# A change to a kernel

A Trainium2 kernel in raw Bass. Each change is traced through the code before it is run; then its result is given, and at the end why.

## The inputs

From the reference program:

~~~python
kernel_name = 'mk_xattn_ffn_d1_seqx_r4_7d5f06'
~~~

The reference program's inputs, by name, type and shape:

~~~text
x: float32 [32, 256, 256]
ctx_1024: float32 [32, 256, 256]
mask_BxS2_bf0: bool [32, 256]
L0_xattn_Wq: float32 [256, 1024]
L0_xattn_Wk: float32 [256, 1024]
L0_xattn_Wv: float32 [256, 1024]
L0_xattn_Wo: float32 [1024, 256]
L0_xattn_bo: float32 [256]
L0_ffn_router_w: float32 [32, 256]
L0_ffn_router_b: float32 [32]
L0_ffn_weights1: float32 [32, 256, 64]
L0_ffn_bias1: float32 [32, 64]
L0_ffn_weights2: float32 [32, 64, 256]
L0_ffn_bias2: float32 [32, 256]
~~~

## The kernel

This version passes the check below. Parts that the changes do not touch are left out, as marked.

~~~python
import numpy as np
import concourse.bass as bass
import concourse.mybir as mybir
F32 = mybir.dt.float32
F32R = mybir.dt.float32r
BF16 = mybir.dt.bfloat16
I32 = mybir.dt.int32
U32 = mybir.dt.uint32
U8 = mybir.dt.uint8
ALU = mybir.AluOpType
ACT = mybir.ActivationFunctionType
AX = mybir.AxisListType
B, N, D, H, DH = 32, 256, 256, 16, 64
INNER = H * DH
E, FH_ = 32, 64
PAIRS = H // 2
STEPS = B * PAIRS
TOK = B * N
PAGE = 128
PAGES = (TOK - (E - 1) + PAGE - 1) // PAGE + (E - 1)
ROW = 260
C_MEAN, C_RSTD, C_ID, C_EXP = 256, 257, 258, 259
GRP = 5
NRT, NFW, NFX, NFO = 24, 3, 4, 8
NFH = 3
NGRP = PAGES // GRP
PRE0 = -(-(E + 1) // GRP)
ROUND = 1.5 * 2.0 ** 23 * PAGE
WARM = 15
PG = 15
FLT_MAX = float(np.finfo(np.float32).max)
EPS = 1e-5
ITEMS = [("v", 1, 0), ("xT", 0, 1), ("v", 2, 0), ("v", 3, 0), None, ("v", 0, 1), None, ("x2T", 0, -1)]
AHEAD = 3
SPLIT_ROWS = B - 2
K_LG = 16
SLOTS = 3
NXR = 3
FIRST, LAST = -13, STEPS + 20
def later(b):
    return 4 if b < SPLIT_ROWS - 1 else 2 if b < SPLIT_ROWS else 0
def items_of(i):
    row, k = i // PAIRS, i % PAIRS
    out = []
    if 0 <= i + AHEAD < STEPS:
        out.append(("qk", (i + AHEAD) // PAIRS, (i + AHEAD) % PAIRS))
    if i == -1:
        out.append(("v", 0, 0))
    elif ITEMS[k] and i != -3:
        kind, idx, ahead = ITEMS[k]
        out.append((kind, row + ahead, idx))
    out += [("lg", b, 0) for b in range(B) if i == PAIRS * b + K_LG + later(b)]
    return [it for it in out if 0 <= it[1] < B]
def attention_ffn_kernel(nc, x, ctx, mask, wq, wk, wv, wo, bo, rwt, rb, w1, w2, b1, out):
# ... lines 55 to 59 left out
    seq = {it: n for n, it in enumerate(order)}
    with ExitStack() as c:
        def sb(name, shape, dt=F32):
            return c.enter_context(nc.sbuf_tensor(name, shape, dt))
        def sem(name):
            return c.enter_context(nc.semaphore(name))
        pages = nc.dram_tensor("pages", [PAGES * PAGE, ROW], F32, kind="Internal").ap()
        pages_g = pages.rearrange("(g p) c -> p g c", p=128)
        with nc.sbuf_tensor("wqkv", [128, 6, 2, INNER], F32R) as WW:
            W = {n: [WW[:, 2 * k + part, :, :] for part in range(2)] for k, n in enumerate("qkv")}
        EW = sb("ew", [128, E, 2 * FH_ + D])
        WO = (sb("woh", [128, PAIRS, D], F32R), sb("wol", [128, PAIRS, D], F32R))
        RWT = sb("rwt", [128, 2, E])
        RB = sb("rb", [128, 2, E])
        BO = sb("bo", [128, 2, D])
# ... lines 75 to 82 left out
        X = sb("x", [128, 2, 2, D])
        CT = sb("ct", [128, 2, 2, N])
        XBO = sb("xbo", [128, 2, 2, D])
        XH = sb("xh", [128, 2, D])
        XT = (sb("xth", [128, 2, 2, N], F32R), sb("xtl", [128, 2, 2, N], F32R))
        CTT = (sb("ctth", [128, 2, 2, N], F32R), sb("cttl", [128, 2, 2, N], F32R))
        QK = sb("qk", [128, SLOTS, 4, N], F32R)
        HD = sb("hd", [128, SLOTS, 2, 3, N], F32R)
        KD = sb("kd", [128, SLOTS, N], F32R)
        V = sb("v", [128, 2, 2, INNER])
        PBT = sb("pbt", [128, 5, 2, 386])
        PB, PT = [PBT[:, n, :, :] for n in (0, 1, 4)], PBT[:, 2:4, :, :]
        OR = sb("or", [128, 2, 516])
        mean = sb("mean", [128, 128])
        OT = (sb("oth", [128, 4, N], F32R), sb("otl", [128, 4, N], F32R))
        MK = sb("mk", [128, 2, N], U8)
        MF = sb("mf", [128, N])
        M = sb("m", [128, 2, 384])
        DG = sb("dg", [128, 2, 128])
# ... lines 102 to 107 left out
        XR = sb("xr", [128, NXR, 2, ROW])
        XX = sb("xx", [128, 2, 2, D])
        XH2, X2T = XX[:, 0, :, :], XX[:, 1, :, :]
        LG = sb("lg", [128, 2, E])
        LS = sb("ls", [128, 2, E])
        X2P = sb("x2p", [128, 3, 2, N], BF16)
        RWP = sb("rwp", [128, 2, 3, E], BF16)
# ... lines 115 to 118 left out
        OH = sb("oh", [128, 2, E], BF16)
        RK = sb("rk", [128, 2, E])
# ... lines 121 to 134 left out
        def parts(a, n, count, at=0):
            return [a[:, at + j * n:at + (j + 1) * n] for j in range(count)]
        RT = parts(v_flat, ROW, 15) + parts(pbt_flat, ROW, NRT - 15)
        FX = parts(xx_flat, D, 4)
        FXT, FHT = parts(x_flat, D, 2), parts(x_flat, 128, NFH, 2 * D)
        FW = parts(ct_flat, 3 * FH_, NFW)
        B1 = xbo_flat[:, 0:E]
        FO = [MF[:, :], OR[:, 0, 0:D], DG[:, :, :].rearrange("p j n -> p (j n)")] + parts(M[:, :, :].rearrange("p j n -> p (j n)"), D, 3) + parts(XH[:, :, :].rearrange("p t d -> p (t d)"), D, 2)
        PIECES = [("q", 0, 128), ("k", 0, 128), ("q", 128, 512), ("k", 128, 512), ("v", 0, 512), ("q", 512, 1024), ("k", 512, 1024),
                  ("v", 512, 1024), ("o", 0, 4), ("o", 4, 8)]
        STG = [v_flat[:, 0:256], v_flat[:, 256:512], v_flat[:, 512:1280], v_flat[:, 1280:2048], pbt_flat[:, 0:1024], xr_flat[:, 0:1024],
               xx_flat[:, :], pbt_flat[:, 1544:2568], v_flat[:, 2048:3072], v_flat[:, 3072:4096]]
        def piece(k, part):
            n, c0, c1 = PIECES[k]
            if n == "o":
                return STG[k].rearrange("p (c n) -> p c n", n=D), WO[part][:, c0:c1, :]
            return STG[k].rearrange("p (c n) -> p c n", c=2), W[n][part][:, :, c0:c1]
        PS = c.enter_context(nc.psum_tensor("ps", [128, 8, 512], F32))
        B_S, B_PT, B_O, B_WO, B_IT = 0, 2, 4, 5, 6
        B_H, B_Y = 2, 4
        SCORES = ((B_S, 0, 0, 0), (B_S, 128, 1, 0), (B_S, N, 0, 1), (B_S + 1, 0, 1, 1))
        RKP = PS[:, B_O, 400:400 + 3 * E]
        l_w = [sem(f"l_w{k}") for k in range(len(PIECES))]
        l_qk = [sem(f"l_qk{j}") for j in range(SLOTS)]
        l_c = [sem(f"l_c{j}") for j in range(5)]
        l_x, l_ct, l_mk = ([sem(f"{n}{j}") for j in range(2)] for n in ("l_x", "l_ct", "l_mk"))
        l_pre = [sem(f"l_pre{k}") for k in range(NGRP - PRE0 + 1)]
        w_lo = [sem(f"w_lo{k}") for k in range(len(PIECES))]
        p_s, p_it, p_pt, p_pv, p_wo, p_rk = (sem(n) for n in ("p_s", "p_it", "p_pt", "p_pv", "p_wo", "p_rk"))
        a_w, a_ex, a_pt, a_oh, a_xt, a_ct, a_qk, a_v, a_x2t = (
            sem(n) for n in ("a_w", "a_ex", "a_pt", "a_oh", "a_xt", "a_ct", "a_qk", "a_v", "a_x2t"))
        (v_c, v_mx, v_rc, v_pn, v_xt, v_st, v_xh, v_dg, v_x2, v_s2, v_xh2, v_lg, v_oh, v_cn, v_pg, v_ad, v_t, v_ql, v_m8, v_mi, v_ex, v_ls) = (
            sem(n) for n in ("v_c", "v_mx", "v_rc", "v_pn", "v_xt", "v_st", "v_xh", "v_dg", "v_x2", "v_s2", "v_xh2",
                             "v_lg", "v_oh", "v_cn", "v_pg", "v_ad", "v_t", "v_ql", "v_m8", "v_mi", "v_ex", "v_ls"))
        g_c, g_rs, g_xb, g_m, g_r2, g_id, g_t, g_kd, g_ct, g_rw, g_p, g_fx, g_oh, g_ol = (
            sem(n) for n in ("g_c", "g_rs", "g_xb", "g_m", "g_r2", "g_id", "g_t", "g_kd", "g_ct", "g_rw", "g_p", "g_fx", "g_oh", "g_ol"))
        g_sc = [[sem(f"g_sc{j}{t}") for t in range(2)] for j in range(NXR)]
        f_rt = [sem(f"f_rt{j}") for j in range(NRT)]
        f_w = [sem(f"f_w{j}") for j in range(3)]
        f_o = [sem(f"f_o{j}") for j in range(NFO)]
        fv_x, fp_t, fa_t, fa_w, fp_h, fa_h, fp_y, fv_o, fv_1 = (
            sem(n) for n in ("fv_x", "fp_t", "fa_t", "fa_w", "fp_h", "fa_h", "fp_y", "fv_o", "fv_1"))
        def flat(a):
            return a.rearrange("p c n -> p (c n)")
        def bank_of(it):
            return B_IT + seq[it] % 2
        def step_of(b, k):
            return PAIRS * b + k + (later(b) if k >= K_LG else 0)
        def row_at(i, k):
            for b in range(B):
                if step_of(b, k) == i:
                    return b
        def first_row_of(g):
            return max(0, -(-(GRP * g - E) // 2))
        def fill_step(g):
            return 2 * g + 4 if g < PRE0 else PAIRS * first_row_of(g) + 8
        SPLITS = {-8: (0, 1), -7: (2,), -6: (3,), -2: (4,), -1: (5, 6), 0: (7,), 2: (8,), 4: (9,)}
        DVE_SPLITS = 5
        K_ST1, K_RS1, K_XH = -12, -9, -8
        K_LOAD, K_CT, K_M, K_DG, K_XB = -16, -8, -6, -1, -3
        K_X2, K_RS2, K_XH2, K_RK, K_PG, K_ADDR = 13, 13, 14, 20, 21, 26
        K_SPLIT = (15, 16, 17, 18, 18)
        block = c.enter_context(nc.Block())
        @block.sync
        def _(sp):
            def load_x(b):
                if b >= 2:
                    sp.wait_ge(v_xh, 2 * (b - 1))
                    sp.wait_ge(g_xb, b - 1)
                sp.dma_start(X[:, b % 2, :, :], x_v[b]).then_inc(l_x[b % 2], 16)
            def load_context(b):
                if b >= 2:
                    sp.wait_ge(g_ct, b - 1)
                sp.dma_start(CT[:, b % 2, :, :], c_v[b]).then_inc(l_ct[b % 2], 16)
            def load_mask(b):
                if b >= 2:
                    sp.wait_ge(g_m, 4 * (b - 1))
                sp.dma_start(MK[:, b % 2, :], mask[b].partition_broadcast(128)).then_inc(l_mk[b % 2], 16)
            def spread(i):
                j = i % SLOTS
                if i == 0:
                    sp.wait_ge(g_kd, 2)
                sp.wait_ge(v_ql, i + 1)
                if i >= SLOTS:
                    sp.wait_ge(p_s, 2 * (i - SLOTS + 1))
                for h in range(2):
                    own, other = slice(64 * h, 64 * h + 64), slice(64 - 64 * h, 128 - 64 * h)
                    sp.dma_start(HD[own, j, h, :, :].bitcast(F32), QK[own, j, 0:3, :].bitcast(F32)).then_inc(l_qk[j], 16)
                    sp.dma_start(HD[other, j, h, 0:2, :].bitcast(F32), QK[own, j, 3:0:-2, :].bitcast(F32)).then_inc(l_qk[j], 16)
                    sp.dma_start(KD[own, j, 128 * h:128 * h + 128].bitcast(F32), QK[own, j, 2, 0:128].bitcast(F32)).then_inc(l_qk[j], 16)
            def weights(k):
                n, c0, c1 = PIECES[k]
                src = {"q": wq, "k": wk, "v": wv, "o": wo}[n].rearrange("(c p) n -> p c n", p=128)
                sp.dma_start(piece(k, 0)[0], src[:, c0:c1, :] if n == "o" else src[:, :, c0:c1]).then_inc(l_w[k], 16)
            load_x(0)
            load_context(0)
# ... lines 231 to 242 left out
            weights(7)
            sp.wait_ge(g_c, 2)
            for i in range(FIRST, LAST):
                if 0 <= i + AHEAD < STEPS:
# ... lines 247 to 283 left out
        def _(pe):
# ... lines 285 to 304 left out
            def transpose_x(it):
                b, bank = it[1], PS[:, bank_of(it), :]
                bank_free(it)
                pe.wait_ge(v_xh, 2 * (b + 1))
                for ch in range(2):
                    for t in range(2):
                        ins = pe.transpose(bank[:, ch * 256 + t * 128:ch * 256 + t * 128 + 128],
                                           XH[:, t, ch * 128:ch * 128 + 128], ident[:, :])
                ins.then_inc(p_it, 1)
# ... lines 314 to 336 left out
            def values_of_context(it):
                _, b, idx = it
                j, t, half, bank = b % 2, idx % 2, idx // 2, PS[:, bank_of(it), :]
                bank_free(it)
                if b == 0 and idx in (0, 2):
                    pe.wait_ge(w_lo[4 if idx == 0 else 7], 1)
                for ch in range(2):
                    (ch_hi, ch_lo), cols = [a[:, j, ch, t * 128:t * 128 + 128] for a in CTT], slice(half * 512, half * 512 + 512)
                    pe.matmul(bank, ch_hi, W["v"][0][:, ch, cols], start=ch == 0, stop=False)
                    pe.matmul(bank, ch_hi, W["v"][1][:, ch, cols], start=False, stop=False)
                    ins = pe.matmul(bank, ch_lo, W["v"][0][:, ch, cols], start=False, stop=ch == 1)
                ins.then_inc(p_it, 1)
            def transpose_x2(it):
                b, bank = it[1], PS[:, bank_of(it), :]
                bank_free(it)
                pe.wait_ge(v_xh2, 2 * (b + 1))
                for ch in range(2):
                    for t in range(2):
                        ins = pe.transpose(bank[:, ch * 256 + t * 128:ch * 256 + t * 128 + 128],
                                           XH2[:, t, ch * 128:ch * 128 + 128], ident[:, :])
                ins.then_inc(p_it, 1)
# ... lines 358 to 380 left out
            def item(it):
                if it[0] == "qk":
                    queries_keys(it)
                elif it[0] == "v":
                    values_of_context(it)
                elif it[0] == "xT":
                    transpose_x(it)
                elif it[0] == "x2T":
                    transpose_x2(it)
                else:
                    route(it)
            def scores(i):
                j = i % SLOTS
                def second(h, dst):
                    pe.matmul(dst, HD[:, j, h, 0, 128:256], HD[:, j, h, 1, :], start=True, stop=False)
                    return pe.matmul(dst, HD[:, j, h, 0, 128:256], HD[:, j, h, 2, :], start=False, stop=True)
# ... lines 397 to 408 left out
            def transposes(i):
                pe.wait_ge(v_pn, 2 * i + 2)
                for h in range(2):
                    if i >= 1:
                        pe.wait_ge(a_pt, 2 * (i - 1) + h + 1)
                    for k in range(3):
                        ins = pe.transpose(PS[:, B_PT + h, k * 128 + k // 2:k * 128 + k // 2 + 128],
                                           PB[i % 3][:, h, k * 128:k * 128 + 128], ident[:, :])
                    ins.then_inc(p_pt, 1)
            def ranks_of(b):
                done = min(step_of(b, K_RK) - 2, STEPS)
                pe.wait_ge(v_oh, 2 * (b + 1))
                pe.wait_ge(a_oh, done)
                pe.matmul(RKP[:, 0:E], tri[:, :], OH[:, 0, :], start=True, stop=True)
                pe.matmul(RKP[:, E:2 * E], tri[:, :], OH[:, 1, :], start=True, stop=False)
                pe.matmul(RKP[:, E:2 * E], ones[:, :], OH[:, 0, :], start=False, stop=True)
                pe.matmul(RKP[:, 2 * E:3 * E], ones[:, :], OH[:, 0, :], start=True, stop=False)
                pe.matmul(RKP[:, 2 * E:3 * E], ones[:, :], OH[:, 1, :], start=False, stop=True).then_inc(p_rk, 1)
            def values(m):
                b, p = divmod(2 * m, PAIRS)
                j = b % 2
                if m >= 1:
                    pe.wait_ge(a_oh, 2 * m)
                pe.wait_ge(v_mx, 4 * min(2 * m + 4, STEPS))
                ranked = row_at(2 * m + 2, K_RK)
                if ranked is not None:
                    pe.wait_ge(v_cn, 2 * (ranked + 1))
                pe.wait_ge(a_pt, 4 * m + 4)
                if m == 0:
                    pe.wait_ge(v_c, 6)
                if p in (0, 4):
                    pe.wait_ge(a_v, 4 * b + (2 if p == 0 else 4))
                def product(step, h, k, bank, at, c0, c1, start, stop):
                    col = (2 * (p + step) + h) * 64
                    return pe.matmul(PS[64 * h:64 * h + 64, bank, at:at + c1 - c0], V[:, j, k, col:col + 64], PT[:, step, h, c0:c1],
                                     start=start, stop=stop)
# ... lines 445 to 450 left out
                for h in range(2):
                    product(1, h, 0, B_O, 257, 128, 257, True, False)
                for h in range(2):
                    ins = product(1, h, 1, B_O, 257, 257, 386, False, True)
                ins.then_inc(p_pv, 1)
            def project(i):
                b, p = divmod(i, PAIRS)
                if b == 0 and p in (0, 4):
                    pe.wait_ge(w_lo[8 + p // 4], 1)
                pe.wait_ge(g_oh, i + 1)
                pe.wait_ge(g_ol, i + 1)
                if p == 0 and b >= 1:
                    pe.wait_ge(v_x2, b)
                for t in range(2):
                    at = 128 * (t if i % 2 == 0 else 1 - t)
                    (oh, ol), (wh, wl) = [a[:, i % 4, at:at + 128] for a in OT], [w[:, p, :] for w in WO]
                    dst = PS[:, B_WO, t * D:t * D + D]
                    pe.matmul(dst, oh, wh, start=p == 0 and t == 0, stop=False, skip_group_check=True)
                    pe.matmul(dst, oh, wl, start=False, stop=False, skip_group_check=True)
                    ins = pe.matmul(dst, ol, wh, start=False, stop=p == PAIRS - 1, skip_group_check=True)
                ins.then_inc(p_wo, 1)
            def keep_warm(n):
                for _ in range(n):
                    pe.matmul(PS[:, B_S, :], XT[0][:, 0, 0, 0:128], XT[0][:, 0, :, :], start=True, stop=True)
            for i in range(FIRST, LAST):
                its = items_of(i)
                if i == STEPS + 3:
                    pe.wait_ge(v_mx, 4 * STEPS)
                    keep_warm(15)
                if i in (0, 1):
                    for it in its:
                        item(it)
                    its = []
                if 0 <= i < STEPS:
                    scores(i)
                if 0 <= i - 2 < STEPS:
                    transposes(i - 2)
                for it in its:
# ... lines 489 to 498 left out
            def f_expert(j):
                pe.wait_ge(f_rt[j % NRT], 16 * (j // NRT + 1))
                experts[j] = pe.value_load(RT[j % NRT][0:1, C_EXP:C_EXP + 1].bitcast(I32), min_val=0, max_val=E - 1)
            def f_transposes(j):
                pe.wait_ge(fv_x, j + 1)
                for ch in range(2):
                    ins = pe.transpose(PS[:, j % 2, ch * 128:ch * 128 + 128], FX[j % NFX][:, ch * 128:ch * 128 + 128], ident[:, :])
                ins.then_inc(fp_t, 1)
            def f_hidden(j):
                pe.wait_ge(fa_t, j + 1)
                pe.wait_ge(fa_w, j + 1)
                for ch in range(2):
                    ins = pe.matmul(PS[:, B_H + j % 2, 0:128], FW[j % NFW][:, ch * FH_:ch * FH_ + 2 * FH_],
                                    FXT[j % 2][:, ch * 128:ch * 128 + 128], start=ch == 0, stop=ch == 1)
                ins.then_inc(fp_h, 1)
            def f_out(j):
                if j == 0:
                    pe.wait_ge(f_w[1], 16)
                pe.wait_ge(fa_h, j + 1)
                if j >= 2:
                    pe.wait_ge(fv_o, j - 1)
                pe.matmul(PS[:, B_Y + j % 2, 0:D], FHT[j % NFH][0:FH_ + 1, :],
                          EW[0:FH_ + 1, bass.ds(experts[j], 1), 2 * FH_:].rearrange("p e n -> p (e n)"), start=True, stop=True).then_inc(fp_y, 1)
# ... lines 522 to 533 left out
        def _(act):
            def split(k):
                act.wait_ge(l_w[k], 16)
                src, hi = piece(k, 0)
                act.copy(hi, src).then_inc(a_w, 1)
# ... lines 539 to 565 left out
            def context_high(b):
                act.wait_ge(l_ct[b % 2], 16 * (b // 2 + 1))
                if b >= 2:
                    act.wait_ge(p_it, max(seq[("qk", b - 2, PAIRS - 1)], seq[("v", b - 2, 3)]) + 1)
                act.copy(flat(CTT[0][:, b % 2, :, :]), flat(CT[:, b % 2, :, :])).then_inc(a_ct, 1)
            def outputs(m):
                act.wait_ge(p_pv, m + 1)
                if m >= 2:
                    act.wait_ge(g_ol, 2 * m - 2)
                act.copy(OR[:, m % 2, 386:514], PS[:, B_S + 1, 256:384]).then_inc(a_oh, 1)
                act.copy(OR[:, m % 2, 0:386], PS[:, B_O, 0:386]).then_inc(a_oh, 1)
            def exponentials(i):
                if i >= 2:
                    act.wait_ge(v_rc, 2 * (i - 1))
                for n, (_bank, _at, h, qb) in enumerate(SCORES):
                    q, buf = 2 * h + qb, PB[i % 3][:, h, qb * 128:128 + 256 * qb]
                    act.wait_ge(v_mx, 4 * i + n + 1)
                    act.activation(buf, buf, ACT.Exp, bias=nm[:, i % 2, q:q + 1], scale=-1.0,
                                   accum_out=sm[:, i % 2, q:q + 1]).then_inc(a_ex, 1)
            def transposed(k):
                if k == 0:
                    act.wait_ge(w_lo[7], 1)
                for h in range(2):
                    act.wait_ge(p_pt, 2 * k + h + 1)
                    if h == 0 and k >= 2:
                        act.wait_ge(p_pv, k // 2)
                    act.copy(PT[:, k % 2, h, 0:385], PS[:, B_PT + h, 0:385]).then_inc(a_pt, 1)
# ... lines 593 to 612 left out
            def f_expert(j):
                act.wait_ge(f_rt[j % NRT], 16 * (j // NRT + 1))
                experts[j] = act.value_load(RT[j % NRT][0:1, C_EXP:C_EXP + 1].bitcast(I32), min_val=0, max_val=E - 1)
            def f_w1(j):
                if j == 0:
                    act.wait_ge(f_w[0], 16)
                if j >= NFW:
                    act.wait_ge(fp_h, j - NFW + 1)
                act.copy(FW[j % NFW][:, 0:2 * FH_], EW[:, bass.ds(experts[j], 1), 0:2 * FH_].rearrange("p e n -> p (e n)")).then_inc(fa_w, 1)
            def f_relu(j):
                if j == 0:
                    act.wait_ge(f_w[2], 16)
                act.wait_ge(fp_h, j + 1)
                if j >= NFH:
                    act.wait_ge(fp_y, j - NFH + 1)
                act.activation(FHT[j % NFH][0:FH_, :], PS[0:FH_, B_H + j % 2, 0:128], ACT.Relu, scale=1.0,
                               bias=B1[0:FH_, bass.ds(experts[j], 1)]).then_inc(fa_h, 1)
            def f_xt(j):
                act.wait_ge(fp_t, j + 1)
                if j >= 2:
                    act.wait_ge(fp_h, j - 1)
                act.copy(FXT[j % 2], PS[:, j % 2, 0:D]).then_inc(fa_t, 1)
            act.wait_ge(p_it, len(order))
            act.wait_ge(fv_1, NFH + NFW)
            for j in range(2):
# ... lines 638 to 645 left out
                    f_expert(j + 2)
                    f_w1(j + 2)
        @block.vector
        def _(dve):
            dve.memset(ones[:, :], 1.0).then_inc(v_c, 1)
            dve.memset(cnt[:, :, :], 0.0).then_inc(v_c, 1)
            dve.memset(incl[:, :, :], 0.0).then_inc(v_c, 1)
            dve.memset(PS[:, B_PT:B_PT + 2, 256:257], 0.0).then_inc(v_c, 1)
            dve.memset(dg4[:, :, :, 1:2], 0.0).then_inc(v_c, 1)
            def split_low(k):
                dve.wait_ge(a_w, k + 1)
                src, hi = piece(k, 0)
                dve.tensor_tensor(piece(k, 1)[1], src, hi.bitcast(F32), ALU.subtract).then_inc(w_lo[k], 1)
            def qk_low(it):
                i = PAIRS * it[1] + it[2]
                dve.wait_ge(a_qk, i + 1)
                dve.tensor_tensor(QK[:, i % SLOTS, 3:1:-1, :], PS[:, bank_of(it), :].rearrange("p (s n) -> p s n", s=2),
                                  QK[:, i % SLOTS, 0:2, :].bitcast(F32), ALU.subtract).then_inc(v_ql, 1)
            def x_low(it):
                b = it[1]
                hi, lo = [flat(t[:, b % 2, :, :]) for t in XT]
                dve.wait_ge(a_xt, b + 1)
                dve.tensor_tensor(lo, PS[:, bank_of(it), :], hi.bitcast(F32), ALU.subtract).then_inc(v_xt, 1)
            def stats1(b, t):
                if t == 0:
                    dve.wait_ge(l_x[b % 2], 16 * (b // 2 + 1))
                    if b >= 1:
                        dve.wait_ge(v_xh, 2 * b)
                dve.bn_stats(st1[:, t, :], X[:, b % 2, t, :]).then_inc(v_st, 1)
            def moments1(b):
                for t in range(2):
                    dve.wait_ge(v_st, 4 * b + t + 1)
                    dve.bn_aggr(mv1[:, t, :], st1[:, t, :]).then_inc(v_st, 1)
            def norm1(b):
                dve.wait_ge(g_rs, 2 * (b + 1))
                dve.wait_ge(v_st, 4 * (b + 1))
                if b >= 1:
                    dve.wait_ge(p_it, seq[("xT", b - 1, 0)] + 1)
                for t in range(2):
                    dve.tensor_scalar(XH[:, t, :], X[:, b % 2, t, :], mv1[:, t, 0:1], rs1[:, t:t + 1],
                                      ALU.subtract, ALU.mult).then_inc(v_xh, 1)
            def degenerate(b):
                j = b % 2
                dve.wait_ge(g_m, 4 * (b + 1))
                if b >= 2:
                    dve.wait_ge(g_fx, 2 * PAIRS * (b - 1))
                dve.tensor_tensor_scan(DG[:, j, :], MF[:, 0:128], MF[:, 0:128], 1.0, ALU.mult, ALU.min).then_inc(v_dg, 1)
                dve.tensor_reduce(dgr[:, :], M[:, j, 0:128], AX.X, ALU.max).then_inc(v_dg, 1)
                dve.wait_ge(v_dg, 3 * b + 2)
                dve.tensor_scalar(dg4[:, j, :, 0], dgr[:, 0:1].to_broadcast([128, 2]),
                                  -FLT_MAX, float(N - 128), ALU.is_equal, ALU.mult).then_inc(v_dg, 1)
            def masked(i):
                b = i // PAIRS
                if i == 0:
                    dve.wait_ge(w_lo[4], 1)
                if i >= 3:
                    dve.wait_ge(p_pt, 2 * (i - 2))
                for n, (bank, at, h, qb) in enumerate(SCORES):
                    q, s, width = 2 * h + qb, slice(qb * 128, 128 + 256 * qb), 128 + 128 * qb
                    if n in (0, 3):
                        dve.wait_ge(p_s, 2 * i + 1 + n // 3)
                    dve.tensor_tensor_reduce(out=PB[i % 3][:, h, s], in0=PS[:, bank, at:at + width], in1=M[:, b % 2, s], scale=-0.125,
                                             scalar=FLT_MAX, op0=ALU.add, op1=ALU.min, accum_out=nm[:, i % 2, q:q + 1]).then_inc(v_mx, 1)
            def normalise(i):
                b, j = i // PAIRS, i % 2
                dve.wait_ge(a_ex, 4 * i + 4)
                if i % PAIRS == 0:
                    dve.wait_ge(v_dg, 3 * (b + 1))
                dve.tensor_tensor(sd[:, j, :], sm[:, j, :], dg4[:, b % 2, :, :].rearrange("p h q -> p (h q)"), ALU.add).then_inc(v_rc, 1)
                dve.wait_ge(v_rc, 2 * i + 1)
                if i >= 2:
                    dve.wait_ge(v_pn, 2 * (i - 1))
                dve.reciprocal(rc[:, j, :], sd[:, j, :]).then_inc(v_rc, 1)
                dve.wait_ge(v_rc, 2 * i + 2)
                recs = rc[:, j, :].rearrange("p (h q) -> p h q", q=2)
                for qb in range(2):
                    buf = PB[i % 3][:, :, qb * 128:128 + 256 * qb]
                    dve.tensor_tensor(buf, buf, recs[:, :, qb:qb + 1].to_broadcast([128, 2, 128 + 128 * qb]), ALU.mult).then_inc(v_pn, 1)
            def residual(b):
                j = b % NXR
                dve.wait_ge(p_wo, PAIRS * (b + 1))
                dve.wait_ge(g_xb, b + 1)
                if b >= NXR:
                    dve.wait_ge(g_sc[j][0], 16 * (b // NXR))
                    dve.wait_ge(g_sc[j][1], 16 * (b // NXR))
                if b == 0:
                    dve.wait_ge(w_lo[5], 1)
                dve.tensor_tensor(XR[:, j, :, 0:D], PS[:, B_WO, :].rearrange("p (t d) -> p t d", t=2), XBO[:, b % 2, :, :],
                                  ALU.add).then_inc(v_x2, 1)
            def stats2(b):
                dve.wait_ge(v_x2, b + 1)
                for t in range(2):
                    dve.bn_stats(st2[:, t, :], XR[:, b % NXR, t, 0:D]).then_inc(v_s2, 1)
            def moments2(b):
                for t in range(2):
                    dve.wait_ge(v_s2, 4 * b + t + 1)
                    dve.bn_aggr(XR[:, b % NXR, t, C_MEAN:C_RSTD + 1], st2[:, t, :]).then_inc(v_s2, 1)
            def norm2(b):
                j = b % NXR
                dve.wait_ge(g_r2, 2 * (b + 1))
                dve.wait_ge(v_s2, 4 * (b + 1))
                if b == 0:
                    dve.wait_ge(w_lo[6], 1)
                else:
                    dve.wait_ge(p_it, seq[("x2T", b - 1, 0)] + 1)
                for t in range(2):
                    dve.tensor_scalar(XH2[:, t, :], XR[:, j, t, 0:D], XR[:, j, t, C_MEAN:C_MEAN + 1], XR[:, j, t, C_RSTD:C_RSTD + 1],
                                      ALU.subtract, ALU.mult).then_inc(v_xh2, 1)
            def logits(b):
                it = ("lg", b, 0)
                dve.wait_ge(p_it, seq[it] + 1)
                if b == 0:
                    dve.wait_ge(l_c[3], 16)
                    dve.wait_ge(l_c[4], 16)
                if b < SPLIT_ROWS:
                    dve.tensor_reduce(LS[:, :, :], PS[:, bank_of(it), 0:6 * E].rearrange("p (t c e) -> p t e c", t=2, c=3), AX.X,
                                      ALU.add).then_inc(v_ls, 1)
                    dve.wait_ge(v_ls, b + 1)
                    dve.tensor_tensor(LG[:, :, :], LS[:, :, :], RB[:, :, :], ALU.add).then_inc(v_lg, 1)
                else:
                    dve.tensor_tensor(LG[:, :, :], PS[:, bank_of(it), 0:2 * E].rearrange("p (t e) -> p t e", t=2), RB[:, :, :],
                                      ALU.add).then_inc(v_lg, 1)
            def greatest(b):
                dve.wait_ge(v_lg, b + 1)
                for t in range(2):
                    dve.max(mx8[:, t, :], LG[:, t, :]).then_inc(v_m8, 1)
            def expert(b):
                dve.wait_ge(v_m8, 2 * (b + 1))
                for t in range(2):
                    dve.max_index(ix8[:, t, :], mx8[:, t, :], LG[:, t, :]).then_inc(v_mi, 1)
            def expert_out(b):
                dve.wait_ge(v_mi, 2 * (b + 1))
                if b >= 1:
                    dve.wait_ge(v_oh, 2 * b)
                dve.tensor_copy(ixf[:, :], ix8[:, :, 0]).then_inc(v_ex, 1)
                dve.tensor_copy(XR[:, b % NXR, :, C_EXP].bitcast(I32), ix8[:, :, 0]).then_inc(v_ex, 1)
            def one_hot(b):
                dve.wait_ge(v_ex, 2 * (b + 1))
                if b >= 1:
                    dve.wait_ge(v_ad, b)
                    dve.wait_ge(p_rk, b)
                for t in range(2):
                    dve.tensor_scalar(OH[:, t, :], iota[:, :], ixf[:, t:t + 1], None, ALU.is_equal).then_inc(v_oh, 1)
            def ranks(b):
                dve.wait_ge(p_rk, b + 1)
                if b >= 1:
                    dve.wait_ge(v_pg, PG * b)
                old, new = cnt[:, b % 2, :], cnt[:, (b + 1) % 2, :]
                dve.tensor_tensor(RK[:, :, :], RKP[:, 0:2 * E].rearrange("p (t e) -> p t e", t=2),
                                  old.unsqueeze(1).to_broadcast([128, 2, E]), ALU.add).then_inc(v_cn, 1)
                dve.tensor_tensor(new, RKP[:, 2 * E:3 * E], old, ALU.add).then_inc(v_cn, 1)
            def two(a):
                return a[:, :].unsqueeze(1).to_broadcast([128, 2, E])
            def new_rows(b):
                dve.wait_ge(v_cn, 2 * b + 2)
                dve.scalar_tensor_tensor(pg_d[:, :], cnt[:, (b + 1) % 2, :], (PAGE - 1) / 2, lim[:, :], ALU.add, ALU.subtract).then_inc(v_pg, 1)
                dve.tensor_tensor(pg_g[:, :, :], RK[:, :, :], two(lim), ALU.is_ge).then_inc(v_pg, 1)
                dve.tensor_tensor(pg_a0[:, :, :], RK[:, :, :], two(off), ALU.add).then_inc(v_pg, 1)
            def new_pages(b):
                dve.wait_ge(v_pg, PG * b + 1)
                dve.tensor_scalar(need_t[:, :], pg_d[:, :], ROUND, ROUND, ALU.add, ALU.subtract).then_inc(v_pg, 1)
            def hand_out(b):
                dve.wait_ge(v_pg, PG * b + 4)
                dve.tensor_tensor_scan(incl[:, b % 2, :], onesf[:, :], need_t[:, :], incl[:, (b + 1) % 2, E - 1:E], ALU.mult, ALU.add).then_inc(v_pg, 1)
                dve.tensor_tensor(pg_nl[:, :], need_t[:, :], lo[:, :], ALU.add).then_inc(v_pg, 1)
            def shift(b):
                dve.wait_ge(v_pg, PG * b + 6)
                dve.tensor_tensor(pg_D[:, :], incl[:, b % 2, :], pg_nl[:, :], ALU.subtract).then_inc(v_pg, 1)
            def moved(b):
                dve.wait_ge(v_pg, PG * b + 7)
                dve.tensor_tensor(pg_gd[:, :, :], pg_g[:, :, :], two(pg_D), ALU.mult).then_inc(v_pg, 1)
            def place(b):
                dve.wait_ge(v_pg, PG * b + 8)
                dve.tensor_tensor(pg_a[:, :, :], pg_a0[:, :, :], pg_gd[:, :, :], ALU.add).then_inc(v_pg, 1)
            def select(b):
                dve.wait_ge(v_pg, PG * b + 9)
                for t in range(2):
                    dve.tensor_tensor_reduce(out=pg_s[:, t, :], in0=OH[:, t, :], in1=pg_a[:, t, :], scale=1.0, scalar=0.0,
                                             op0=ALU.mult, op1=ALU.add, accum_out=adr[:, t:t + 1]).then_inc(v_pg, 1)
            def addresses(b):
                dve.wait_ge(v_pg, PG * b + 11)
                if b >= 2:
                    dve.wait_ge(g_sc[(b - 2) % NXR][0], 16 * ((b - 2) // NXR + 1))
                    dve.wait_ge(g_sc[(b - 2) % NXR][1], 16 * ((b - 2) // NXR + 1))
                dve.tensor_copy(adri[:, b % 2, :], adr[:, :]).then_inc(v_ad, 1)
                dve.scalar_tensor_tensor(pg_nD[:, :], need_t[:, :], 0.0, pg_D[:, :], ALU.is_gt, ALU.mult).then_inc(v_pg, 1)
                dve.tensor_tensor(lim[:, :], lim[:, :], need_t[:, :], ALU.add).then_inc(v_pg, 1)
            def update(b):
                dve.wait_ge(v_pg, PG * b + 12)
                dve.tensor_tensor(off[:, :], off[:, :], pg_nD[:, :], ALU.add).then_inc(v_pg, 1)
                dve.tensor_tensor(lo[:, :], pg_nl[:, :], pg_nD[:, :], ALU.add).then_inc(v_pg, 1)
            dve.wait_ge(g_c, 13)
            dve.wait_ge(v_c, 5)
            for i in range(FIRST, LAST):
                its = items_of(i)
                for k in SPLITS.get(i, ()):
                    if k < DVE_SPLITS:
                        split_low(k)
                if i == 0:
                    qk_low(its[0])
                    its = []
                if i == 1:
                    dve.wait_ge(w_lo[7], 1)
                    dve.memset(PT[:, :, :, 385:386], 1.0 / N).then_inc(v_c, 1)
                if (b := row_at(i, K_PG)) is not None:
                    ranks(b)
                if 0 <= i < STEPS:
                    masked(i)
                if 0 <= i - 1 < STEPS:
                    normalise(i - 1)
                if (b := row_at(i, K_ST1 + 2)) is not None:
                    moments1(b)
                if (b := row_at(i, K_XH)) is not None:
                    norm1(b)
                if (b := row_at(i, K_DG)) is not None:
                    degenerate(b)
                if (b := row_at(i, K_X2)) is not None:
                    residual(b)
                    stats2(b)
                    moments2(b)
                if (b := row_at(i, K_XH2)) is not None:
                    norm2(b)
# ... lines 868 to 904 left out
            def f_norm(j):
                dve.wait_ge(f_rt[j % NRT], 16 * (j // NRT + 1))
                if j >= NFX:
                    dve.wait_ge(fp_t, j - NFX + 1)
                r = RT[j % NRT]
                dve.tensor_scalar(FX[j % NFX], r[:, 0:D], r[:, C_MEAN:C_MEAN + 1], r[:, C_RSTD:C_RSTD + 1],
                                  ALU.subtract, ALU.mult).then_inc(fv_x, 1)
            def f_final(j):
                dve.wait_ge(fp_y, j + 1)
                if j >= NFO:
                    dve.wait_ge(f_o[j % NFO], 16 * (j // NFO))
                dve.scalar_tensor_tensor(FO[j % NFO], PS[:, B_Y + j % 2, 0:D], 0.0, RT[j % NRT][:, 0:D],
                                         ALU.max, ALU.add).then_inc(fv_o, 1)
# ... lines 918 to 928 left out
        def _(gp):
# ... lines 930 to 947 left out
            def split_low(k):
                gp.wait_ge(a_w, k + 1)
                src, hi = piece(k, 0)
                gp.tensor_tensor(piece(k, 1)[1], src, hi.bitcast(F32), ALU.subtract).then_inc(w_lo[k], 1)
            def rstd1(b):
                gp.wait_ge(v_st, 4 * (b + 1))
                if b >= 1:
                    gp.wait_ge(v_xh, 2 * b)
                gp.tensor_scalar(ve1[:, :], mv1[:, :, 1], EPS, None, ALU.add).then_inc(g_t, 1)
                gp.wait_ge(g_t, b + 1)
                gp.tensor_tensor(rs1[:, :], ve1[:, :], mhalf[:, :], ALU.pow).then_inc(g_rs, 2)
                gp.wait_ge(g_rs, 2 * (b + 1))
            def context_low(b):
                hi, lo = [flat(t[:, b % 2, :, :]) for t in CTT]
                gp.wait_ge(a_ct, b + 1)
                gp.tensor_tensor(lo, flat(CT[:, b % 2, :, :]), hi.bitcast(F32), ALU.subtract).then_inc(g_ct, 1)
            def split_router():
                gp.wait_ge(l_c[2], 16)
                gp.tensor_copy(RWP[:, :, 0, :], RWT[:, :, :]).then_inc(g_rw, 1)
                gp.wait_ge(g_rw, 1)
                gp.tensor_tensor(rw_rest[:, :, :], RWT[:, :, :], RWP[:, :, 0, :], ALU.subtract).then_inc(g_rw, 1)
                gp.wait_ge(g_rw, 2)
                gp.tensor_copy(RWP[:, :, 1, :], rw_rest[:, :, :]).then_inc(g_rw, 1)
                gp.wait_ge(g_rw, 3)
                gp.tensor_tensor(rw_rest[:, :, :], rw_rest[:, :, :], RWP[:, :, 1, :], ALU.subtract).then_inc(g_rw, 1)
                gp.wait_ge(g_rw, 4)
                gp.tensor_copy(RWP[:, :, 2, :], rw_rest[:, :, :]).then_inc(g_rw, 1)
                gp.wait_ge(g_rw, 5)
            def split_x2(b, n):
                if n == 0:
                    gp.wait_ge(a_x2t, b + 1)
                    if b >= 1:
                        gp.wait_ge(p_it, seq[("lg", b - 1, 0)] + 1)
                else:
                    gp.wait_ge(g_p, 5 * b + n)
                x2, part = flat(X2T[:, :, :]), flat(X2P[:, n // 2, :, :])
                if n % 2:
                    gp.tensor_tensor(x2, x2, part, ALU.subtract).then_inc(g_p, 1)
                else:
                    gp.tensor_copy(part, x2).then_inc(g_p, 1)
            def x_bias(b):
                if b == 0:
                    gp.wait_ge(l_c[0], 16)
                    gp.wait_ge(l_c[1], 16)
                gp.wait_ge(l_x[b % 2], 16 * (b // 2 + 1))
                if b >= 2:
                    gp.wait_ge(v_x2, b - 1)
                gp.tensor_tensor(XBO[:, b % 2, :, :], X[:, b % 2, :, :], BO[:, :, :], ALU.add).then_inc(g_xb, 1)
# ... lines 996 to 1012 left out
            def rstd2(b):
                j = b % NXR
                gp.wait_ge(v_s2, 4 * (b + 1))
                gp.tensor_scalar(ve2[:, :], XR[:, j, :, C_RSTD], EPS, None, ALU.add).then_inc(g_r2, 1)
                gp.wait_ge(g_r2, 2 * b + 1)
                gp.tensor_tensor(XR[:, j, :, C_RSTD], ve2[:, :], mhalf[:, :], ALU.pow).then_inc(g_r2, 1)
                gp.iota(XR[:, j, :, C_ID].bitcast(I32), [[128, 2]], base=N * b, channel_multiplier=1).then_inc(g_id, 1)
            def dispatch(b):
                gp.wait_ge(v_ad, b + 1)
                gp.wait_ge(g_id, b + 1)
                if b == 0:
                    gp.wait_ge(l_pre[0], 16 * PRE0)
                for g in range(PRE0, NGRP):
                    if first_row_of(g) == b:
                        gp.wait_ge(l_pre[g - PRE0 + 1], 16)
                for t in range(2):
                    gp.indirect_dma_start(pages[:, :], bass.IndirectOffsetOnAxis(adri[:, b % 2, t:t + 1], 0), XR[:, b % NXR, t, :], None,
                                          bounds_check=PAGES * PAGE - 1, oob_is_err=False).then_inc(g_sc[b % NXR][t], 16)
            def out_split(k):
                raw, j = OR[:, k // 2 % 2, :], k // PAIRS % 2
                if k % 2:
                    first, means = raw[:, 386:514], raw[:, 385:386]
                    queries = raw[:, 257:515].rearrange("p (t n) -> p t n", n=129)[:, :, 0:128]
                else:
                    first, means = raw[:, 0:128], raw[:, 256:257]
                    queries = raw[:, 0:256].rearrange("p (t n) -> p t n", n=128)
                high, low = [o[:, k % 4, :].rearrange("p (t n) -> p t n", n=128) for o in OT]
                gp.wait_ge(a_oh, 2 * (k // 2) + 2)
                gp.tensor_tensor(mean[:, :], DG[:, j, :], means.to_broadcast([128, 128]), ALU.mult).then_inc(g_fx, 1)
                gp.wait_ge(g_fx, 2 * k + 1)
                gp.tensor_tensor(first, first, mean[:, :], ALU.add).then_inc(g_fx, 1)
                gp.wait_ge(g_fx, 2 * k + 2)
                if k >= 4:
                    gp.wait_ge(p_wo, k - 3)
                gp.tensor_copy(high, queries).then_inc(g_oh, 1)
                gp.wait_ge(g_oh, k + 1)
                gp.tensor_tensor(low, queries, high.bitcast(F32), ALU.subtract).then_inc(g_ol, 1)
            for i in range(FIRST, LAST):
                if 0 <= i - 4 < STEPS:
                    out_split(i - 4)
                if i == PAIRS:
                    split_router()
                if i == K_M:
                    gp.memset(HD[:, :, :, 2, :].bitcast(F32), 0.0).then_inc(g_kd, 1)
                    gp.memset(KD[:, :, :].bitcast(F32), 0.0).then_inc(g_kd, 1)
                for k in SPLITS.get(i, ()):
                    if k >= DVE_SPLITS:
                        split_low(k)
                if (b := row_at(i, K_RS1)) is not None:
                    rstd1(b)
                if (b := row_at(i, K_CT)) is not None:
                    context_low(b)
                if (b := row_at(i, K_M)) is not None:
                    mask_tile(b)
# ... lines 1067 to 1080 left out
_OUTS = [((B, N, D), "float32")]
def kernel(x, ctx_1024, mask_BxS2_bf0, L0_xattn_Wq, L0_xattn_Wk, L0_xattn_Wv, L0_xattn_Wo, L0_xattn_bo, L0_ffn_router_w,
# ... lines 1083 to 1094 left out
    for name, a in given.items():
        a = _np.ascontiguousarray(a)
        arrays[f"in_{name}_dram"] = a
        args.append(nc.dram_tensor(f"in_{name}_dram", a.shape, _mybir.dt.from_np(a.dtype), kind="ExternalInput").ap())
    for i, (shape, dtype) in enumerate(_OUTS):
        args.append(nc.dram_tensor(f"out_{i}_dram", shape, _mybir.dt.from_np(_np.dtype(dtype)), kind="ExternalOutput").ap())
# ... lines 1101 to 1104 left out
~~~

## The check

Each version is built for the chip and then run in the instruction-level simulator with its race detector on. The run must end, and the outputs must be finite and agree with the reference within bounds. A version can fail by a data race, a semaphore race, a deadlock, NaN or inf, wrong values, a read of memory that it has not written, or a refusal by the build. The simulator fills memory that was never written with NaN and refuses most reads of bytes that still belong to an earlier tile. The race detector takes semaphore waits and drains, with what follows from them, as order. Queue order serves between TensorE's matmuls and transposes, except in the row-tile case below; on another engine it does not order a compute instruction's write after an earlier compute instruction's read, whatever the distance. It also counts as data races, when nothing orders them, two engines on one PSUM bank and 32-partition quadrant, reads included; two matmuls from different row tiles of one tiling mode into one bank and quadrant; and two Pool instructions in which different Q7 cores both read or both write the same 16 partitions, the cores being counted from each operand's start partition. A wait on an engine's compute instruction covers its earlier compute instructions. Most reads of SBUF or PSUM bytes last written under another tensor's name are refused, padding included.

## Change 1, to the kernel above

~~~diff
--- before.py
+++ after.py
@@ -38,7 +38,7 @@
 NXR = 3
 FIRST, LAST = -13, STEPS + 20
 def later(b):
-    return 4 if b < SPLIT_ROWS - 1 else 2 if b < SPLIT_ROWS else 0
+    return 4 if b < SPLIT_ROWS else 2 if b < B - 1 else 0
 def items_of(i):
     row, k = i // PAIRS, i % PAIRS
     out = []
@@ -163,11 +163,11 @@
         p_s, p_it, p_pt, p_pv, p_wo, p_rk = (sem(n) for n in ("p_s", "p_it", "p_pt", "p_pv", "p_wo", "p_rk"))
         a_w, a_ex, a_pt, a_oh, a_xt, a_ct, a_qk, a_v, a_x2t = (
             sem(n) for n in ("a_w", "a_ex", "a_pt", "a_oh", "a_xt", "a_ct", "a_qk", "a_v", "a_x2t"))
-        (v_c, v_mx, v_rc, v_pn, v_xt, v_st, v_xh, v_dg, v_x2, v_s2, v_xh2, v_lg, v_oh, v_cn, v_pg, v_ad, v_t, v_ql, v_m8, v_mi, v_ex, v_ls) = (
+        (v_c, v_mx, v_rc, v_pn, v_xt, v_st, v_xh, v_dg, v_x2, v_s2, v_xh2, v_lg, v_oh, v_cn, v_pg, v_ad, v_t, v_ql, v_m8, v_mi, v_ex, v_ls, v_hd, v_of, v_oth, v_otl) = (
             sem(n) for n in ("v_c", "v_mx", "v_rc", "v_pn", "v_xt", "v_st", "v_xh", "v_dg", "v_x2", "v_s2", "v_xh2",
-                             "v_lg", "v_oh", "v_cn", "v_pg", "v_ad", "v_t", "v_ql", "v_m8", "v_mi", "v_ex", "v_ls"))
-        g_c, g_rs, g_xb, g_m, g_r2, g_id, g_t, g_kd, g_ct, g_rw, g_p, g_fx, g_oh, g_ol = (
-            sem(n) for n in ("g_c", "g_rs", "g_xb", "g_m", "g_r2", "g_id", "g_t", "g_kd", "g_ct", "g_rw", "g_p", "g_fx", "g_oh", "g_ol"))
+                             "v_lg", "v_oh", "v_cn", "v_pg", "v_ad", "v_t", "v_ql", "v_m8", "v_mi", "v_ex", "v_ls", "v_hd", "v_of", "v_oth", "v_otl"))
+        g_c, g_rs, g_xb, g_m, g_r2, g_id, g_t, g_ct, g_rw, g_p, g_fx, g_oh, g_ol = (
+            sem(n) for n in ("g_c", "g_rs", "g_xb", "g_m", "g_r2", "g_id", "g_t", "g_ct", "g_rw", "g_p", "g_fx", "g_oh", "g_ol"))
         g_sc = [[sem(f"g_sc{j}{t}") for t in range(2)] for j in range(NXR)]
         f_rt = [sem(f"f_rt{j}") for j in range(NRT)]
         f_w = [sem(f"f_w{j}") for j in range(3)]
@@ -191,7 +191,7 @@
         SPLITS = {-8: (0, 1), -7: (2,), -6: (3,), -2: (4,), -1: (5, 6), 0: (7,), 2: (8,), 4: (9,)}
         DVE_SPLITS = 5
         K_ST1, K_RS1, K_XH = -12, -9, -8
-        K_LOAD, K_CT, K_M, K_DG, K_XB = -16, -8, -6, -1, -3
+        K_LOAD, K_CT, K_M, K_DG, K_XB = -16, -8, -6, 0, -3
         K_X2, K_RS2, K_XH2, K_RK, K_PG, K_ADDR = 13, 13, 14, 20, 21, 26
         K_SPLIT = (15, 16, 17, 18, 18)
         block = c.enter_context(nc.Block())
@@ -213,7 +213,7 @@
             def spread(i):
                 j = i % SLOTS
                 if i == 0:
-                    sp.wait_ge(g_kd, 2)
+                    sp.wait_ge(v_hd, 2)
                 sp.wait_ge(v_ql, i + 1)
                 if i >= SLOTS:
                     sp.wait_ge(p_s, 2 * (i - SLOTS + 1))
@@ -457,8 +457,12 @@
                 b, p = divmod(i, PAIRS)
                 if b == 0 and p in (0, 4):
                     pe.wait_ge(w_lo[8 + p // 4], 1)
-                pe.wait_ge(g_oh, i + 1)
-                pe.wait_ge(g_ol, i + 1)
+                if i < STEPS - 1:
+                    pe.wait_ge(g_oh, i + 1)
+                    pe.wait_ge(g_ol, i + 1)
+                else:
+                    pe.wait_ge(v_oth, 1)
+                    pe.wait_ge(v_otl, 1)
                 if p == 0 and b >= 1:
                     pe.wait_ge(v_x2, b)
                 for t in range(2):
@@ -476,7 +480,7 @@
                 its = items_of(i)
                 if i == STEPS + 3:
                     pe.wait_ge(v_mx, 4 * STEPS)
-                    keep_warm(15)
+                    keep_warm(5)
                 if i in (0, 1):
                     for it in its:
                         item(it)
@@ -652,6 +656,8 @@
             dve.memset(incl[:, :, :], 0.0).then_inc(v_c, 1)
             dve.memset(PS[:, B_PT:B_PT + 2, 256:257], 0.0).then_inc(v_c, 1)
             dve.memset(dg4[:, :, :, 1:2], 0.0).then_inc(v_c, 1)
+            dve.memset(HD[:, :, :, 2, :].bitcast(F32), 0.0).then_inc(v_hd, 1)
+            dve.memset(KD[:, :, :].bitcast(F32), 0.0).then_inc(v_hd, 1)
             def split_low(k):
                 dve.wait_ge(a_w, k + 1)
                 src, hi = piece(k, 0)
@@ -698,6 +704,8 @@
                 b = i // PAIRS
                 if i == 0:
                     dve.wait_ge(w_lo[4], 1)
+                if i % PAIRS == 0:
+                    dve.wait_ge(g_m, 4 * (b + 1))
                 if i >= 3:
                     dve.wait_ge(p_pt, 2 * (i - 2))
                 for n, (bank, at, h, qb) in enumerate(SCORES):
@@ -721,6 +729,22 @@
                 for qb in range(2):
                     buf = PB[i % 3][:, :, qb * 128:128 + 256 * qb]
                     dve.tensor_tensor(buf, buf, recs[:, :, qb:qb + 1].to_broadcast([128, 2, 128 + 128 * qb]), ALU.mult).then_inc(v_pn, 1)
+            def last_out_split():
+                k = STEPS - 1
+                raw, j = OR[:, k // 2 % 2, :], k // PAIRS % 2
+                first, means = raw[:, 386:514], raw[:, 385:386]
+                queries = raw[:, 257:515].rearrange("p (t n) -> p t n", n=129)[:, :, 0:128]
+                high, low = [o[:, k % 4, :].rearrange("p (t n) -> p t n", n=128) for o in OT]
+                dve.wait_ge(a_oh, STEPS)
+                dve.wait_ge(p_it, seq[("xT", B - 1, 0)] + 1)
+                dve.tensor_tensor(XH[:, 0, 0:128], DG[:, j, :], means.to_broadcast([128, 128]), ALU.mult).then_inc(v_of, 1)
+                dve.wait_ge(v_of, 1)
+                dve.tensor_tensor(first, first, XH[:, 0, 0:128], ALU.add).then_inc(v_of, 1)
+                dve.wait_ge(v_of, 2)
+                dve.wait_ge(p_wo, k - 3)
+                dve.tensor_copy(high, queries).then_inc(v_oth, 1)
+                dve.wait_ge(v_oth, 1)
+                dve.tensor_tensor(low, queries, high.bitcast(F32), ALU.subtract).then_inc(v_otl, 1)
             def residual(b):
                 j = b % NXR
                 dve.wait_ge(p_wo, PAIRS * (b + 1))
@@ -838,6 +862,8 @@
             dve.wait_ge(v_c, 5)
             for i in range(FIRST, LAST):
                 its = items_of(i)
+                if i == K_XH:
+                    norm1(0)
                 for k in SPLITS.get(i, ()):
                     if k < DVE_SPLITS:
                         split_low(k)
@@ -853,9 +879,11 @@
                     masked(i)
                 if 0 <= i - 1 < STEPS:
                     normalise(i - 1)
+                if i == STEPS + 2:
+                    last_out_split()
                 if (b := row_at(i, K_ST1 + 2)) is not None:
                     moments1(b)
-                if (b := row_at(i, K_XH)) is not None:
+                if (b := row_at(i, K_XH)) is not None and b >= 1:
                     norm1(b)
                 if (b := row_at(i, K_DG)) is not None:
                     degenerate(b)
@@ -1048,13 +1076,10 @@
                 gp.wait_ge(g_oh, k + 1)
                 gp.tensor_tensor(low, queries, high.bitcast(F32), ALU.subtract).then_inc(g_ol, 1)
             for i in range(FIRST, LAST):
-                if 0 <= i - 4 < STEPS:
+                if 0 <= i - 4 < STEPS - 1:
                     out_split(i - 4)
                 if i == PAIRS:
                     split_router()
-                if i == K_M:
-                    gp.memset(HD[:, :, :, 2, :].bitcast(F32), 0.0).then_inc(g_kd, 1)
-                    gp.memset(KD[:, :, :].bitcast(F32), 0.0).then_inc(g_kd, 1)
                 for k in SPLITS.get(i, ()):
                     if k >= DVE_SPLITS:
                         split_low(k)
~~~

### Trace

1. The hunks, in order.
 - `later`: row 29 goes from 2 to 4, row 30 from 0 to 2, row 31 stays 0. This moves, for those rows, every stage with k >= 16 that is placed by `row_at`, and every `lg` item.
 - Semaphores: `v_hd`, `v_of`, `v_oth`, `v_otl` added, `g_kd` removed.
 - `K_DG` goes from -1 to 0.
 - `spread` waits on `v_hd` for 2.
 - `project(255)` waits on `v_oth` and `v_otl`.
 - `keep_warm` goes from 15 to 5.
 - The memsets of HD and KD move from Pool to the start of DVE.
 - `masked` waits on `g_m` at each row start.
 - `last_out_split` is new on DVE (OR, DG, XH, OT), run at step 258.
 - `norm1(0)` moves to the top of step -8.
 - Pool runs `out_split` only for k 0..254.

2. Row schedule. Bases 8b + later for rows 28..31 were 228, 234, 240, 248; they are now 228, 236, 242, 248. The gaps were 6, 6, 8 and are 8, 6, 6. Bases are distinct, so `row_at` stays unambiguous. The last row's `dispatch` is at 248 + 26 = 274, below LAST = 276.

3. Can a gap of 6 deadlock `one_hot`, which does `dve.wait_ge(v_ad, b)`? `addresses(29)` is at 260; `addresses(30)` is at 266, and `ranks_of(31)`, which needs `one_hot(31)`, is at 248 + 20 = 268. The call sites are left out, but relative positions depend only on the gap, and gap 6 occurred at 28→29 and 29→30. `ranks(30)` at 263 needs PG*30 on `v_pg`, the whole page chain of row 29; the old pair 28→29 had the same spacing (255 against 253). Row 31 against 30 is spaced alike, with the unsplit `logits` branch for both.

4. Items. `lg` 29 is at 252, `x2T` 30 at 255, `lg` 30 at 258, `x2T` 31 at 263, `lg` 31 at 264. Row 29 now has the spacing of rows 0..28: `x2T` 247, splits at 247, 252, 253, 254, 254, the next `x2T` at 255. Is X2T overwritten under `lg` 30? `x2T` 31 follows it on PE, whose matmuls start and complete in program order, and a copy that waits for 31's `p_it` covers 30. The two-bank alternation puts `lg` 30 on the bank of `lg` 29, read by `logits(29)` well before 258. bank_free, evacuate and route are partly left out.

5. RKP shares bank 4 with the `values` output. `row_at(2 * m + 2, K_RK)` for m = 127 asks for step 256: now row 29 (236 + 20), so `values(127)` waits for `v_cn` 60. `ranks(29)` runs at the top of DVE step 257 after `ranks_of(29)` at PE step 256, which waits for `a_oh` 254, `outputs(126)`. For a middle row, m = 4b + 11 has the same spacing (m = 51 for b = 10). Rows 30 and 31 rank at 262 and 268 with `a_oh` 256, after all values. `ranks_of(31)` waits for `v_oh` 64, behind `ranks(30)` on DVE. No bank meeting remains.

6. HD and KD. Is anything written before the zeroes? `sp.wait_ge(v_hd, 2)` stands before the first spread DMA; both increments are from DVE with nothing before them but memsets, and 2 is the total. PE gets the zeroes through the DMA's `l_qk`. WW is aliased with later tensors, first EW, 32*384*4 = 49152 bytes against 6*2*1024*4 = 49152, so HD is not within it if allocation follows the printed order. The staging list names V, PBT, XR and XX only. The one printed `g_kd` wait went with the block.

7. `K_DG` = 0. `degenerate(b)` now follows `masked(8b)`, which used to lean on its `g_m` wait. The added `dve.wait_ge(g_m, 4 * (b + 1))` at i = 0, 8, ..., 248 supplies it; Pool's mask tile is at 8b - 6. `normalise(8b)` is at 8b + 1 and waits for `v_dg` 3(b+1), already issued. DG for Pool's `out_split(8b)` at 8b + 4 is ordered through `v_pn`, PT, `p_pv`, `a_oh`. The wait for `g_fx` 16(b-1) needs k = 8b - 9 at Pool step 8b - 5: earlier; for b = 31 it is 480 of the 510 now made. Does mask_tile(b+1), at 8b + 2, overwrite MF under the scan? Its own waits are left out; step 8b still precedes it, so a wait on `v_dg` makes no cycle.

8. `norm1(0)` at the top of -8 needs `g_rs` 2 (Pool step -9) and `v_st` 4 (moments at -10): both earlier. The later call is guarded by `b >= 1`, so `v_xh` still counts two a row; `xT` 0 is at -7.

9. `last_out_split`, k = 255, m = 127: OR slot 1, DG slot 1, OT slot 3. Does step 258 on DVE wait on something behind it? `a_oh` 256 needs `values(127)`, which needs `v_mx` 1024 (step 255), `v_pn` (step 256) and `v_cn` 60 (step 257). `p_wo` 252 needs `project(251)`. Before these PE meets `x2T` 30, needing `norm2(30)` of DVE step 254. The next PE demand on later DVE work is `ranks_of(30)` at 262. Pool's `out_split(254)` at 258 needs no DVE work past this. `residual(31)`, at 261, wants `p_wo` 256 and comes after. No cycle shows.

10. Races in that block. XH: `p_it` of `xT` 31 (PE step 241) closes PE's reads. DG[1]: DVE waited for `v_dg` 96 in `normalise(248)`. OR[1]: DVE touches 257..384, 385, 386..513; Pool's k = 254 touches 0..256; disjoint. OT[3]: `p_wo` 252 closes `project(251)`, which had itself waited for Pool's writes. Inside, `v_of` 1, `v_of` 2 and `v_oth` 1 each separate writer and reader; the Trainium skill's VectorE page says the drain does not make a same-engine read after write safe, so these waits matter and are present. All operands are in SBUF and start at partition 0, two-input quadrants equal, dtypes as in Pool's form.

11. PE waits for `v_oth` 1 and `v_otl` 1, each made once, and `project(254)` still waits for 255 of `g_oh` and `g_ol`. `outputs(127)` asks for `g_ol` 252: available. In the tail FO reuses XH, DG and OR[0]; `fp_y` follows `project(255)` on PE, so Pool's reads and DVE's block are done. A left-out tail wait on 512 of `g_fx` or 256 of `g_ol` would hang, but none is printed.

12. `keep_warm(5)` writes the same bank 0 after the same wait. Semaphores come to about 151 of the 256 on the core, of which some are reserved.

13. Nothing printed yields a fault. The riskiest new access is DVE's use of OR, XH and OT beside Pool and PE; `dve.wait_ge(a_oh, STEPS)`, `dve.wait_ge(p_wo, k - 3)` and the `p_it` wait close it. The remaining doubt lies in left-out waits. The forecast is a pass.

Verdict before the run: it passes the check (chance of passing: 86 in 100).

### Result

The version passed the check. It also gave the right result on a Trainium2 chip.

## Why change 1 passed

A near version failed with a data race:

~~~text
RaceCondition: Single-core race (core 0)
READ(m) without proper synchronization with prior op WRITE(m) which is Pool instruction #24, but this READ is only synchronized with Pool instructions through #21.
Prior Instruction I-35663 :  PL TensorScalarAffineSelect out=[dt.float32@m_set:[[768, 128], [1, 128]]] in=[R[Pool_val_-8388609_35664], dt.float32@m_set+128:[[768, 128], [1, 128]]] base=0 pattern=[[-1, 128]] channel_multiplier=1 compare_op=AluOpType.is_ge fill_value=nan  update:S[g_m]++1
[cut]
~~~

From that version to this one:

~~~diff
--- before.py
+++ after.py
@@ -705,4 +705,6 @@
                 if i == 0:
                     dve.wait_ge(w_lo[4], 1)
+                if i % PAIRS == 0:
+                    dve.wait_ge(g_m, 4 * (b + 1))
                 if i >= 3:
                     dve.wait_ge(p_pt, 2 * (i - 2))
~~~

The easiest break was the move of `K_DG` from -1 to 0. While `degenerate(b)` ran one step before `masked(8b)` on DVE, its `dve.wait_ge(g_m, 4 * (b + 1))` also covered the read of `M[:, b % 2, s]` in `masked`. With `K_DG` at 0, `degenerate` is called after `masked` in the same step, so that cover is gone. The added lines `if i % PAIRS == 0:` and `dve.wait_ge(g_m, 4 * (b + 1))` give `masked` its own wait at the first step of each row; later steps of the row stand behind it on DVE.

The near version lacks just those two lines. Its message names a READ of `m` against a Pool `TensorScalarAffineSelect` that writes `m` and increments `g_m`: ordered with Pool only through #21, while the write is #24. The reader is cut off; it is likely the `tensor_tensor_reduce` in `masked(0)`, whose `in1` is M.

The rule comes from the check: semaphore waits and drains, with what follows from them, make order, and a wait on a compute instruction covers earlier compute instructions of that engine. In the kernel before the change, `degenerate`'s earlier wait gave the protection.

The trace in hindsight. The forecast was right. Step 7 decided it: it saw that `masked` had leaned on `degenerate`'s `g_m` wait and named the added line. The near version's race confirms that step. Step 13 is false in its ranking: "The riskiest new access is DVE's use of OR, XH and OT" — the nearest break was the read of M in `masked`. The recounts hold: bases 228, 236, 242, 248; last `dispatch` at 274; `v_cn` 60; `g_fx` 480 of 510; 49152 bytes. Steps 4, 7 and 11 left doubts on unprinted lines (bank_free and evacuate, mask_tile's waits, tail waits on `g_fx` or `g_ol`); the pass settles these for the simulator, and the chip gave the right result in the run made. Step 6 rested on allocation following the printed order. Step 4 gave row 29's splits the steps 252, 253, 254, 254 although the Pool lines that place them are left out, and these are probably wrong: a split behind `out_split(250)` at Pool step 254 would need `values(125)`, which PE reaches only at step 253 or later, behind `lg` 29 at 252, which should need that split.

To carry over. When a stage that waits on a semaphore is moved after another reader on the same engine, check whether that reader relied on the moved wait, and look for its own wait before its first read.
